# A change to a kernel

A Trainium2 kernel in raw Bass. Each change is traced through the code before it is run; then its result is given, and at the end why.

## The inputs

From the reference program:

~~~python
kernel_name = 'mk_perceiver_d1_seqx_r8_1e314c'
~~~

The reference program's inputs, by name, type and shape:

~~~text
x: float32 [1, 128, 512]
ctx_4096: float32 [1, 2048, 512]
L0_xattn_Wq: float32 [512, 512]
L0_xattn_Wk: float32 [512, 128]
L0_xattn_Wv: float32 [512, 128]
L0_xattn_Wo: float32 [512, 512]
L0_attn_in_proj_w: float32 [18560, 512]
L0_attn_conv_w: float32 [10240, 1, 4]
L0_attn_conv_b: float32 [10240]
L0_attn_dt_bias: float32 [128]
L0_attn_D: float32 [128]
L0_attn_norm_w: float32 [8192]
L0_attn_out_proj_w: float32 [512, 8192]
L0_ffn_W_gate: float32 [512, 8]
L0_ffn_b_gate: float32 [8]
L0_ffn_W_e: float32 [8, 512, 512]
L0_ffn_b_e: float32 [8, 512]
~~~

## The kernel

This version passes the check below. Parts that the changes do not touch are left out, as marked.

~~~python
from contextlib import ExitStack
import concourse.bass as bass
from concourse import mybir
F32 = mybir.dt.float32
BF16 = mybir.dt.bfloat16
F32R = mybir.dt.float32r
ALU = mybir.AluOpType
ACT = mybir.ActivationFunctionType
AX = mybir.AxisListType
P = 128
DM = 512
KC = DM // P
SK = 2048
HD = 16
KVH = 8
REP = 4
# ... lines 17 to 27 stand in the diff
QN = 2
SBANKS = (4, 5, 7)
def score_bank(s, b):
    return SBANKS[(b + 2 * s) % 3]
NG = 8
GH = 16
GB = 8
HB = GB // 2
TAPS = 4
GROUP = GB * P
NPAR = 8
DT_MIN, DT_MAX = 0.001, 100.0
NE = 8
EPS = 1e-5
# ... lines 42 to 46 left out
def build(nc, d):
    ctx = ExitStack()
    with ctx:
        def sb(name, shape, dt=F32):
            return ctx.enter_context(nc.sbuf_tensor(name, shape, dt))
        def sem(name):
            return ctx.enter_context(nc.semaphore(name))
        res = sb("res", [P, DM])
        xn = sb("xn", [P, DM])
        xT = sb("xT", [P, KC, P])
        cst = sb("cst", [P, C_END])
        identb = sb("identb", [P, P], BF16)
        warm = xT[:, 0:2].rearrange("p k n -> p (k n)").bitcast(BF16)
        par = sb("par", [P, NG + 3, GB * NPAR])
        par_v = par[:, :, :].rearrange("p n (b c) -> p n b c", c=NPAR)
        cpar = sb("cpar", [P, GB, NPAR])
        wdt = sb("wdt", [P, KC, P])
        wgate = sb("wgate", [P, KC, NE])
        dtb = sb("dtb", [P, P])
        bgate = sb("bgate", [P, NE])
        dt = sb("dt", [P, P])
        dA = sb("dA", [P, P])
        cscol = sb("cscol", [P, P])
        sqs = sb("sqs", [P, P])
        small = sb("small", [P, 160])
        be_raw = sb("be_raw", [P, DM])
        be_hl = sb("be_hl", [P, DM], F32R)
        sel = sb("sel", [P, NE, P], F32R)
        ps = ctx.enter_context(nc.psum_tensor("ps", [P, 8, 512], F32))
# ... lines 76 to 79 left out
        lower = cst[:, C_LT:C_LT + NE * NE].rearrange("p (e j) -> p e j", e=NE)
        stats = small[:, 0:6]
        mean = small[:, 6:7]
        mv2 = small[:, 6:8]
        vareps = small[:, 8:9]
        rstd = small[:, 9:10]
        neghalf = small[:, 10:11]
        ones1 = small[:, 11:12]
        gvar = small[:, 12:13]
        grstd = small[:, 13:14]
        mx = small[:, 16:24]
        nm = small[:, 24:28]
        mparts = small[:, 28:32].bitcast(BF16).rearrange("p (r c) -> p r c", c=2)
        rden = small[:, 32:64]
# ... lines 94 to 100 stand in the diff
            wg = early.enter_context(nc.sbuf_tensor("wg", [P, GB, KC, P], F32))
            wx = early.enter_context(nc.sbuf_tensor("wx", [P, GB, KC, P], F32))
            A = early.enter_context(nc.sbuf_tensor("arena_a", [P, 20480], F32))
        wo_l = sb("wo_low", [P, GB, DM], F32R)
        yw_h = sb("yw_high", [P, GB, P], F32R)
        yw_l = sb("yw_low", [P, GB, P], F32R)
        weg_h = sb("we_high_g", [P, 2, KC, DM], F32R)
        wex_h = sb("we_high_x", [P, 2, KC, DM], F32R)
        wo_h = sb("wo_high", [P, GB, DM], F32R)
        with ExitStack() as early:
            we = early.enter_context(nc.sbuf_tensor("we", [P, NE, KC, DM], F32))
        we_l = sb("we_low", [P, NE, KC, DM], F32R)
        x_h, x_l = yw_h[:, 0:KC], yw_l[:, 0:KC]
        weo_h = wo_h[:, :, :].rearrange("p (s k) n -> p s k n", s=2)
        wel_h = wo_l[:, :, :].rearrange("p (s k) n -> p s k n", s=2)
        e_high = [(wex_h, weg_h, weo_h, wel_h)[p // 2][:, p % 2] for p in range(NE)]
        wc_v = wo[:, :].rearrange("p (b k f) -> p b k f", b=GB, k=KC)
        wo_v = wo[:, :].rearrange("p (b n) -> p b n", b=GB)
        def carve(arena, sizes):
            at, out = 0, []
            for n in sizes:
                out.append(arena[:, at:at + n])
                at += n
            assert at <= arena.shape[1], (at, arena.shape)
            return out
        woa_s, pvs_s, pb_s, _, ctx_s = carve(A, [KC * DM, KVH * 512, 8 * 512, 2048, 4 * KC * 512])
        ctxT = ctx_s.rearrange("p (t k n) -> p t k n", t=4, k=KC)
# ... lines 128 to 142 stand in the diff
        otok = wq_s[:, 1024:1024 + DM]
        (xs_s, xdt_s, em_s, xd_s, yg_s, yw_s, cb_s, csd_s, dif_s) = carve(
            B, [1024, 1024, 2048, 1024, 1024, 1024, 1024, 2048, 2048])
        xs = xs_s.rearrange("p (b n) -> p b n", b=GB)
        xdt = xdt_s.rearrange("p (h n) -> p h n", h=GH)
        em = em_s.rearrange("p (c h n) -> p c h n", c=4, h=4)
        xd = xd_s.rearrange("p (b n) -> p b n", b=GB)
        yg = yg_s.rearrange("p (b n) -> p b n", b=GB)
        sq = yw_s.rearrange("p (n b) -> p n b", b=GB)
        bt = bc[:, 0:1024].rearrange("p (g n) -> p g n", g=NG)
        ct = bc[:, 1024:2048].rearrange("p (g n) -> p g n", g=NG)
        cbm = cb_s.rearrange("p (g n) -> p g n", g=NG)
        z, nz, ez, ez1, lnz, dz, rz = (em_s[:, n * P:(n + 1) * P] for n in range(7))
        csrow = em_s[:, 7 * P:8 * P]
        csd_v, dif = (x.rearrange("p (c h n) -> p c h n", c=4, h=4) for x in (csd_s, dif_s))
        re_ = B[:, 0:4 * DM].rearrange("p (b n) -> p b n", b=4)
        cmp1 = yg_s[:, 0:64].rearrange("p (e j) -> p e j", e=NE)
        cmp2 = yg_s[:, 64:128].rearrange("p (e j) -> p e j", e=NE)
        ld_x, ld_cst, ld_wq, ld_wk, ld_wv, ld_woa = map(sem, ["ld_x", "ld_cst", "ld_wq", "ld_wk", "ld_wv", "ld_woa"])
        ld_ctx = [sem(f"ld_ctx{t}") for t in range(4)]
        ld_par, ld_wdt, ld_wx, ld_wg, ld_wo, ld_be = map(
            sem, ["ld_par", "ld_wdt", "ld_wx", "ld_wg", "ld_wo", "ld_be"])
        ld_we, ld_we0, ld_we12 = sem("ld_we"), sem("ld_we0"), sem("ld_we12")
        be_high, be_ready, wol_last = sem("be_high"), sem("be_ready"), sem("wol_last")
        cs_stored, ld_cs0, ld_cs, cst_psum = map(sem, ["cs_stored", "ld_cs0", "ld_cs", "cst_psum"])
        ld_kq = [sem(f"ld_kq{s}") for s in range(SLOTS)]
        ld_kq_early, ld_ctx0 = sem("ld_kq_early"), [sem("ld_ctx0a"), sem("ld_ctx0b")]
        warm_set = sem("warm_set")
        stored = sem("stored")
# ... lines 172 to 178 stand in the diff
        scores, probs, pv_groups, pv_saved = map(sem, ["scores", "probs", "pv_groups", "pv_saved"])
        combined, comb_copied, otr, onorm, ot_psum, ot_copied, attn_psum, attn_added = map(
            sem, ["combined", "comb_copied", "otr", "onorm", "ot_psum", "ot_copied", "attn_psum", "attn_added"])
        dt_psum, dt_step, dt_act = map(sem, ["dt_psum", "dt_step", "dt_act"])
        proj_psum, tap_done, conv_step, silu_done, cpar_set = map(
            sem, ["proj_psum", "tap_done", "conv_step", "silu_done", "cpar_set"])
        cb_psum, cb_ready, cs_psum, cs_step, differences, clamped, decay_done, em_ready = map(
            sem, ["cb_psum", "cb_ready", "cs_psum", "cs_step", "differences", "clamped", "decay_done", "em_ready"])
        xtok_psum, xdt_ready, xd_ready, gate_psum, sg_done, y_psum, u_done, yg_ready = map(
            sem, ["xtok_psum", "xdt_ready", "xd_ready", "gate_psum", "sg_done", "y_psum", "u_done", "yg_ready"])
        sq_done, sqs_ready, ss_psum, gvar_ready, grstd_ready, o_psum, o_added = map(
            sem, ["sq_done", "sqs_ready", "ss_psum", "gvar_ready", "grstd_ready", "o_psum", "o_added"])
        woh_ready, wol_ready, ywh_ready, ywl_ready = map(sem, ["woh_ready", "wol_ready", "ywh_ready", "ywl_ready"])
        weh_ready, wel_ready, x_parts = map(sem, ["weh_ready", "wel_ready", "x_parts"])
# ... lines 193 to 200 stand in the diff
            sp.dma_start(wk, d["wk"]).then_inc(ld_wk, 16)
            for n in range(2):
                sp.dma_start(ctxT[:, 0, 2 * n:2 * n + 2], d["ctx"][0][:, 2 * n:2 * n + 2]).then_inc(ld_ctx0[n], 16)
            sp.dma_start(res[:], d["x"]).then_inc(ld_x, 16)
            sp.dma_start(ctxT[:, 1], d["ctx"][1]).then_inc(ld_ctx[1], 16)
            sp.dma_start(cst[:], d["cst"]).then_inc(ld_cst, 16)
            sp.dma_start(wq, d["wq"]).then_inc(ld_wq, 16)
            for t in range(2, 4):
                sp.dma_start(ctxT[:, t], d["ctx"][t]).then_inc(ld_ctx[t], 16)
            sp.dma_start(wv, d["wv"]).then_inc(ld_wv, 16)
# ... lines 211 to 244 stand in the diff
            sp.dma_start(woa, d["woa"]).then_inc(ld_woa, 16)
            sp.dma_start(wdt[:], d["wdt"]).then_inc(ld_wdt, 16)
            sp.dma_start(wgate[:], d["wgate"]).then_inc(ld_wdt, 16)
            sp.dma_start(wg[:], d["wbc"][0]).then_inc(ld_wg, 16)
            def load_expert(e, done):
                sp.dma_start(we[:, e], d["we"][e]).then_inc(done, 16)
# ... lines 251 to 258 stand in the diff
                    sp.dma_start(wx[:], d["wx"][0]).then_inc(ld_wx, 16)
                load_expert(i, ld_we)
            sp.wait_ge(proj_psum, 2)
            sp.dma_start(wg[:], d["wg"][0]).then_inc(ld_wg, 16)
            def load_cs(g):
                sp.dma_start(csd_s, d["cs"][bass.ds(g, 1)].to_broadcast([P, GH * P])).then_inc(ld_cs, 16)
            sp.wait_ge(cs_step, 1)
            sp.dma_start(d["cs"].rearrange("g (h n) -> (g h) n", h=GH), csrow).then_inc(cs_stored, 16)
            sp.wait_ge(cs_stored, 16)
            sp.dma_start(dif_s, d["cs"][0:1].to_broadcast([P, GH * P])).then_inc(ld_cs0, 16)
            load_cs(1)
            sp.wait_ge(proj_psum, 4)
            sp.dma_start(wo_v, d["wout"][0]).then_inc(ld_wo, 16)
            def reload(g, first=False, last=False, rows=True):
# ... lines 273 to 280 left out
                if rows and not last:
# ... lines 282 to 286 left out
                                 ).then_inc(ld_wg, 16)
            reload(0, first=True)
            load_expert(0, ld_we0)
            with sp.Fori(1, NG - 2) as g:
                reload(g)
            reload(NG - 2, rows=False)
            reload(NG - 1, last=True)
            for e in range(1, SLOTS):
                load_expert(e, ld_we12)
            for h in range(2):
                sp.wait_ge(e_added, NE + h)
                sp.dma_start(d["out"][:, DM // 2 * h:DM // 2 * (h + 1)],
                             res[:, DM // 2 * h:DM // 2 * (h + 1)]).then_inc(stored, 16)
            sp.wait_ge(stored, 32)
# ... lines 301 to 307 stand in the diff
            for n, (what, value) in enumerate(fills):
                if n:
                    pool.wait_ge(const_set, n)
                if n == 2:
                    rstd_of(0)
                pool.memset(what, value).then_inc(const_set, 1)
            def v_slot(i, s):
                pool.tensor_copy(vw[:, s, :, 0:HD], vall[:, :, i, :]).then_inc(vslot_ready, 1)
# ... lines 316 to 324 stand in the diff
                                 ).then_inc(cpar_set, 1)
            pool.wait_ge(ld_par, 48)
            def skip_term(g, first=False):
                pool.wait_ge(silu_done, g * 2 + 6)
                if not first:
                    pool.wait_ge(yg_ready, g * 2)
                dcol = par[:, bass.ds(g + 2, 1), :].rearrange("p o (b c) -> p (o b) c", c=NPAR)[:, :, 5:6]
                pool.tensor_tensor(xd, xs, dcol.to_broadcast([P, GB, P]), ALU.mult).then_inc(xd_ready, 1)
            def decay_differences(g, first=False):
                if first:
                    pool.wait_ge(ld_cs0, 16)
                else:
                    pool.wait_ge(ld_cs, g * 16)
                rows = dif if first else csd_v
                for c in range(4):
                    if not first:
                        pool.wait_ge(clamped, g * 4 + (c - 3))
                    pool.tensor_tensor(dif[:, c], rows[:, c], cscol[:, bass.ds(g * GH + 4 * c, 4)].unsqueeze(2)
                                       .to_broadcast([P, 4, P]), ALU.subtract).then_inc(differences, 1)
            def weights_low(g, q):
                pool.wait_ge(woh_ready, g * 4 + (q + 1))
                pool.tensor_tensor(wo_l[:, 2 * q:2 * q + 2], wo_v[:, 2 * q:2 * q + 2],
                                   wo_h[:, 2 * q:2 * q + 2], ALU.subtract).then_inc(wol_ready, 1)
# ... lines 348 to 361 left out
                conv_params(g + 3)
                if not first:
                    group_rstd(g - 1)
                weights_low(g, 0)
            pool.wait_ge(cs_step, 2)
            decay_differences(0, first=True)
            group(0, first=True)
            group(1)
            with pool.Fori(2, NG - 1) as g:
                group(g)
            group(NG - 1, last=True)
            weights_low(NG - 1, 1)
            group_rstd(NG - 1)
# ... lines 375 to 397 stand in the diff
                act.activation(pvs[:, bass.ds(i, 1)].rearrange("p o n -> p (o n)"), ps[:, 6, :],
                               ACT.Copy).then_inc(pv_saved, 1)
            def attend(i, s, first=False, last=False):
                for b in range(NKB):
                    if b == 4 and not first:
                        save_pv(i - 1)
                    if b == NKB - 1 and not last:
                        take_maxima(i + 1, (s + 1) % SLOTS)
                    act.wait_ge(scores, i * NKB + b + 1)
                    if not first or b >= 8:
# ... lines 408 to 413 stand in the diff
                    attend(t * 3 + (1 + u), (1 + u) % SLOTS)
            attend(KVH - 1, (KVH - 1) % SLOTS, last=True)
            save_pv(KVH - 1)
            act.wait_ge(xt_psum, 2)
            act.activation(xT[:, 2:4], ps[:, 5, 0:2 * P].rearrange("p (k n) -> p k n", k=2),
                           ACT.Copy).then_inc(xt_half, 1)
            act.wait_ge(dt_step, 2)
            act.activation(ez, nz, ACT.Exp).then_inc(dt_act, 1)
            act.wait_ge(dt_step, 3)
            act.activation(lnz, ez1, ACT.Ln).then_inc(dt_act, 1)
            def take(n, h, banks, cp):
                act.wait_ge(proj_psum, n * 2 + h + 1)
                for b in range(HB):
# ... lines 427 to 443 left out
            def weights_high(g, qs):
                act.wait_ge(ld_wo, g * 16 + 32)
                for q in qs:
                    act.activation(wo_h[:, 2 * q:2 * q + 2], wo_v[:, 2 * q:2 * q + 2],
                                   ACT.Copy).then_inc(woh_ready, 1)
            def operand_high(g):
                act.wait_ge(cpar_set, g + 1)
                for h in range(2):
                    act.wait_ge(yg_ready, g * 2 + h + 1)
                    for b in range(HB * h, HB * h + HB):
                        last = act.activation(yw_h[:, b], yg[:, b], ACT.Copy, scale=cpar[:, b, 6:7])
# ... lines 455 to 467 left out
            def expert_high(p):
                e = ORDER[p]
                for h in range(2):
                    act.activation(e_high[p][:, 2 * h:2 * h + 2], we[:, e, 2 * h:2 * h + 2],
                                   ACT.Copy).then_inc(weh_ready, 1)
            def group(g, first=False, last=False):
# ... lines 474 to 483 left out
                if last:
                    act.wait_ge(ld_we, 16 * (NE - SLOTS))
# ... lines 486 to 511 left out
            act.activation(x_h, ps[:, 6, :].rearrange("p (k n) -> p k n", k=KC), ACT.Copy).then_inc(x_parts, 1)
# ... lines 513 to 515 left out
            def relu(p, cols=slice(0, DM), h=0):
# ... lines 517 to 520 left out
                act.activation(re_[:, p % 4, cols], ps[:, E_BANK[p] + h, cols], ACT.Relu,
# ... lines 522 to 525 left out
            for h in range(2):
                relu(NE - 1, cols=halves[h], h=h)
        @block.vector
        def _(dve):
            def layer_norm(n):
                dve.bn_stats(stats, res[:]).then_inc(ln_step, 1)
                dve.wait_ge(ln_step, n * 4 + 1)
                dve.bn_aggr(mv2, stats).then_inc(ln_step, 1)
                dve.wait_ge(ln_step, n * 4 + 2)
                dve.tensor_scalar(vareps, small[:, 7:8], EPS, None, ALU.add).then_inc(ln_step, 1)
                dve.wait_ge(rstd_ready, n + 1)
                dve.tensor_scalar(xn[:], res[:], mean, rstd, ALU.subtract, ALU.mult).then_inc(ln_step, 1)
            def take_transposed(n, bank):
                dve.wait_ge(xt_psum, n + 1)
                dve.tensor_copy(xT[:], ps[:, bank, :].rearrange("p (k n) -> p k n", k=KC)).then_inc(xt_copied, 1)
            dve.memset(xT[:, 0:2], 0.0).then_inc(warm_set, 1)
            dve.wait_ge(ld_x, 16)
            layer_norm(0)
# ... lines 544 to 558 stand in the diff
            dve.tensor_tensor(be_hl[BLO:BROWS, :], be_raw[BLO:BROWS, :], be_hl[BLO:BROWS, :],
                              ALU.subtract).then_inc(be_ready, 1)
            def maxima(i, first=False):
                for c in range(8):
                    dve.wait_ge(row_scores, i * 8 + c + 1)
                    dve.tensor_reduce(mx[:, c:c + 1], ps[:, 2 * (c % 2):2 * (c % 2) + 2, :],
                                      AX.XY, ALU.max).then_inc(row_maxed, 1)
                dve.wait_ge(row_maxed, i * 8 + 8)
                dve.tensor_reduce(nm, mx.rearrange("p (c r) -> p r c", c=2), AX.X, ALU.max,
                                  negate=True).then_inc(m_step, 1)
                dve.wait_ge(m_step, i * 3 + 1)
                if not first:
                    dve.wait_ge(m_rows, i)
                dve.tensor_copy(mparts[:, :, 0], nm).then_inc(m_step, 1)
                dve.wait_ge(m_step, i * 3 + 2)
                dve.tensor_tensor(mparts[:, :, 1], nm, mparts[:, :, 0], ALU.subtract).then_inc(m_step, 1)
            maxima(0, first=True)
            with dve.Fori(1, KVH) as i:
# ... lines 577 to 594 left out
            normalize(by_kv[0], tokens[:, :, :, 0:HD], rden0, tokens[:, :, :, HD:HD + 1], 0)
            take_features(0, slice(0, 2))
            normalize(by_kv[1][:, :, 0:3], tokens[:, :, 0:3, 0:HD], rden1, tokens[:, :, 0:3, HD:HD + 1], 1)
            take_features(1, slice(2, 3))
            last_head = ps[:, 3, 0:P].rearrange("p (r c) -> p r c", r=REP)
            normalize(otok[:, 448:512].rearrange("p (r c) -> p r c", r=REP), last_head[:, :, 0:HD],
                      rden[:, 28:32].unsqueeze(2), last_head[:, :, HD:HD + 1], 2)
            take_features(2, slice(3, 4))
# ... lines 603 to 657 left out
            def gated(g, first=False):
# ... lines 659 to 662 left out
                for h in range(2):
                    at = slice(HB * h, HB * h + HB)
                    dve.wait_ge(y_psum, g * 2 + h + 1)
                    dve.tensor_tensor(yg[:, at], ps[:, 4 + h, :].rearrange("p (b n) -> p b n", b=HB),
                                      xd[:, at], ALU.add).then_inc(u_done, 1)
                    dve.wait_ge(u_done, g * 2 + h + 1)
                    dve.tensor_tensor(yg[:, at], yg[:, at], ps[:, 2 + h, :].rearrange("p (b n) -> p b n", b=HB),
# ... lines 670 to 675 left out
            def operand_low(g):
                for h in range(2):
                    dve.wait_ge(ywh_ready, g * 2 + h + 1)
                    for b in range(HB * h, HB * h + HB):
                        last = dve.scalar_tensor_tensor(yw_l[:, b], yg[:, b], cpar[:, b, 6:7], yw_h[:, b],
                                                        ALU.mult, ALU.subtract)
                    last.then_inc(ywl_ready, 1)
            def weights_low(g, q):
                dve.wait_ge(woh_ready, g * 4 + q + 1)
                at = slice(2 * q, 2 * q + 2)
                dve.tensor_tensor(wo_l[:, at], wo_v[:, at], wo_h[:, at], ALU.subtract).then_inc(wol_last, 1)
            def expert_low(p, hs=(0, 1)):
                e = ORDER[p]
                for h in hs:
                    dve.wait_ge(weh_ready, p * 2 + h + 1)
                    dve.tensor_tensor(we_l[:, e, 2 * h:2 * h + 2], we[:, e, 2 * h:2 * h + 2],
                                      e_high[p][:, 2 * h:2 * h + 2], ALU.subtract).then_inc(wel_ready, 1)
# ... lines 693 to 746 left out
            dve.tensor_tensor(x_l, ps[:, 6, :].rearrange("p (k n) -> p k n", k=KC), x_h,
                              ALU.subtract).then_inc(x_parts, 1)
# ... lines 749 to 765 left out
            def add_expert(p, cols=slice(0, DM), h=0):
# ... lines 767 to 769 left out
                dve.tensor_tensor(res[:, cols], res[:, cols], re_[:, p % 4, cols], ALU.add).then_inc(e_added, 1)
# ... lines 771 to 776 left out
            for h in range(2):
                add_expert(NE - 1, cols=halves[h], h=h)
        @block.tensor
        def _(pe):
            steady = cst[:, 0:256].bitcast(BF16)
            def keep_warm(n, bank):
                for _ in range(n):
                    pe.matmul(ps[:, bank, :], identb[:], steady, start=True, stop=True)
            def transpose_xn(n, src, bank, half=None):
                for k in range(KC):
                    at = P * k
                    if half is not None and k >= 2:
                        bank, at = half, P * (k - 2)
                    last = pe.transpose(ps[:, bank, at:at + P], src[:, P * k:P * k + P], ident)
                last.then_inc(xt_psum, 1)
            def project_k(t, ks=range(KC)):
# ... lines 793 to 798 left out
                if ks[-1] == KC - 1:
                    last.then_inc(qk_psum, 1)
# ... lines 801 to 815 left out
                                     start=k == 0, stop=k == KC - 1)
            last.then_inc(qk_psum, 1)
            for t in range(QN, 4):
                project_k(t)
            pe.wait_ge(ld_wv, 16)
            def project_v(t, b):
                if b == 0 and t >= 2:
                    pe.wait_ge(v_copied, t - 1)
                for k in range(KC):
                    last = pe.matmul(ps[:, 4 + t % 2, P * b:P * b + P], ctxT[:, t, k, P * b:P * b + P],
                                     wv[:, k], start=k == 0, stop=k == KC - 1)
                if b == 3:
                    last.then_inc(v_psum, 1)
            def rows(i, s, c, first=False):
# ... lines 830 to 856 stand in the diff
                    pe.wait_ge(vslot_ready, i + 1)
                for j in range(4):
# ... lines 859 to 873 stand in the diff
                columns(i, s, 5)
                rows(i + 1, after, 4)
                columns(i, s, 6)
                rows(i + 1, after, 5)
                product(i, s, 0)
                columns(i, s, 7)
                columns(i, s, 8)
                rows(i + 1, after, 6)
                columns(i, s, 9)
                columns(i, s, 10)
                rows(i + 1, after, 7)
                columns(i, s, 11)
                product(i, s, 1)
                columns(i, s, 12)
                columns(i, s, 13)
# ... lines 889 to 894 stand in the diff
                    rows(i + 2, (s + 2) % SLOTS, 1)
                pe.wait_ge(probs, i * NKB + 14)
                maxima_to_rows(i + 1, s)
                product(i, s, 2)
                if turns is not None:
                    rows(i + 2, (s + 2) % SLOTS, 2)
            def quarter(i, s, grp, filler=None):
                columns(i, s, 4 * grp)
                columns(i, s, 4 * grp + 1)
                if grp in (1, 2):
                    product(i, s, grp - 1)
                elif grp == 0:
                    product(i - 1, (s + 2) % SLOTS, 3)
                if filler is not None:
                    filler(0)
                columns(i, s, 4 * grp + 2)
# ... lines 911 to 917 stand in the diff
                    project_v(n_v // 4, n_v % 4)
# ... lines 919 to 938 stand in the diff
                                            - (KQ_LOADS - KQ_REST) * ((u + 2) % SLOTS == 0))
                    head_rest(t * 3 + u, u, turns)
                    head_start(t * 3 + (u + 1), (u + 1) % SLOTS)
            head_rest(KVH - 2, (KVH - 2) % SLOTS)
            def combine(f, js):
                pe.wait_ge(pv_saved, 4 * f + js[-1] + 1)
                for j in js:
                    last = pe.matmul(ps[32 * j:32 * j + 32, (0, 3)[f], :], comb, pvs[:, 4 * f + j],
                                     start=True, stop=True, tile_position=(0, 32 * j))
                last.then_inc(combined, 1)
            def by_token(f, n):
                pe.wait_ge(comb_copied, f + 1)
                if f:
# ... lines 952 to 955 left out
            def last_by_token():
                pe.wait_ge(pv_saved, KVH)
                for r in range(REP):
                    last = pe.matmul(ps[:, 3, 32 * r:32 * r + 32], pvs[:, KVH - 1, P * r:P * r + P], comb,
# ... lines 960 to 972 left out
            i, s = KVH - 1, (KVH - 1) % SLOTS
            pe.wait_ge(row_maxed, 8 * KVH)
# ... lines 975 to 985 left out
            product(i, s, 3)
# ... lines 987 to 993 left out
            transpose_xn(1, xn, 6, half=5)
# ... lines 995 to 1001 left out
            def project(w, banks, done, halves=(0, 1)):
                for b in range(HB * halves[0], HB * halves[-1] + HB):
# ... lines 1004 to 1006 left out
                    if b % HB == HB - 1:
                        last.then_inc(done, 1)
# ... lines 1009 to 1016 left out
            def out_proj(g, first=False, last_group=False):
                if not first:
                    pe.wait_ge(o_added, g)
                for n in range(3):
                    for b in range(GB):
# ... lines 1022 to 1027 left out
                        elif n == 2 and b % 2 == 0:
# ... lines 1029 to 1043 left out
            def group(g, first=False, second=False):
# ... lines 1045 to 1075 left out
                for b in range(GB):
                    for o in range(2):
                        h = 2 * b + o
                        last = pe.matmul(ps[64 * o:64 * o + 64, 4 + b // HB, P * (b % HB):P * (b % HB) + P],
                                         xdt[:, h], em[:, h // 4, h % 4], start=True, stop=True,
                                         tile_position=(0, 64 * o))
# ... lines 1082 to 1090 left out
            def bias(p, bank, cols=slice(0, DM)):
                pe.matmul(ps[:, bank, cols], sel[:, ORDER[p]], be_hl[:, cols], start=True, stop=False)
# ... lines 1093 to 1100 left out
            def expert(p, bank, cols=slice(0, DM), h=0):
                e = ORDER[p]
                if p >= 6:
                    pe.wait_ge(r_ready, p - 5 + h)
                    bias(p, bank, cols)
                for n in range(3):
                    for k in range(KC):
# ... lines 1108 to 1111 left out
                        w = we_l[:, e, k, cols] if n == 2 else e_high[p][:, k, cols]
                        if p == 0 and k == 0 and n < 2:
                            pe.wait_ge(x_parts, n + 1)
                        last = pe.matmul(ps[:, bank, cols], (x_l if n == 1 else x_h)[:, k], w,
# ... lines 1116 to 1124 left out
            for h in range(2):
                expert(NE - 1, E_BANK[NE - 1] + h, cols=halves[h], h=h)
def kernel(x, ctx_4096, L0_xattn_Wq, L0_xattn_Wk, L0_xattn_Wv, L0_xattn_Wo, L0_attn_in_proj_w,
# ... lines 1128 to 1142 left out
    cst[:, C_COMB:C_COMB + HD] = (i % 32)[:, None] == np.arange(HD)[None, :]
    cst[:, C_COMB + HD:C_COMB + 32] = ((i % 32) == HD)[:, None]
# ... lines 1145 to 1148 left out
    a["x"] = np.asarray(x).reshape(P, DM)
    a["ctx"] = np.asarray(ctx_4096).reshape(4, 512, KC, P).transpose(0, 3, 2, 1)
    wq = np.asarray(L0_xattn_Wq).reshape(DM, KVH, REP, HD).transpose(0, 2, 1, 3).reshape(DM, DM)
# ... lines 1152 to 1156 left out
    def blocks(rows):
        return rows.reshape(-1, GB, P, KC, P).transpose(0, 4, 1, 3, 2)
# ... lines 1159 to 1162 left out
    a["wout"] = np.asarray(L0_attn_out_proj_w).reshape(DM, NG, GB, P).transpose(1, 3, 2, 0)
    cols = np.zeros((P, NG + 3, GB, NPAR), f)
    order = list(range(NG, NG + 2)) + list(range(NG))
    cols[:, :NG + 2, :, 0:TAPS] = np.asarray(L0_attn_conv_w).reshape(NG + 2, GB, P, TAPS).transpose(2, 0, 1, 3)[:, order]
    cols[:, :NG + 2, :, 4] = np.asarray(L0_attn_conv_b).reshape(NG + 2, GB, P).transpose(2, 0, 1)[:, order]
    cols[:, 2:NG + 2, :, 5] = np.repeat(np.asarray(L0_attn_D), 64).reshape(NG, GB, P).transpose(2, 0, 1)
    cols[:, 3:, :, 6] = np.asarray(L0_attn_norm_w).reshape(NG, GB, P).transpose(2, 0, 1)
    a["par"] = cols.reshape(P, NG + 3, GB * NPAR)
# ... lines 1171 to 1173 left out
    a["we"] = np.asarray(L0_ffn_W_e).reshape(NE, KC, P, DM).transpose(0, 2, 1, 3)
    a["be"] = np.asarray(L0_ffn_b_e).reshape(NE, DM)
# ... lines 1176 to 1182 left out
    d["out"] = nc.dram_tensor("out", (1, P, DM), F32, kind="ExternalOutput").ap().rearrange("a b c -> (a b) c")
# ... lines 1184 to 1186 left out
~~~

## The check

Each version is built for the chip and then run in the instruction-level simulator with its race detector on. The run must end, and the outputs must be finite and agree with the reference within bounds. A version can fail by a data race, a semaphore race, a deadlock, NaN or inf, wrong values, a read of memory that it has not written, or a refusal by the build. The simulator fills memory that was never written with NaN and refuses most reads of bytes that still belong to an earlier tile.

## Change 1, to the kernel above

~~~diff
--- before.py
+++ after.py
@@ -17,11 +17,16 @@
 NKB = SK // P
 KCOLS, QCOLS = SK, REP * P
 SLOTS = 3
-PAIRS = [(0, 0), (0, 1), (0, 2), (1, 0), (1, 1), (2, 0)]
-KROWS = HD * len(PAIRS)
-MROWS = 2
+EVEN = SK // 2
+HALF = EVEN + QCOLS
+PART = SK + QCOLS
+K_PART, Q_PART = (0, 1, 0), (0, 0, 1)
+ROWS_AT = (0, HD, 2 * HD + 2)
+TROWS = 3 * HD + 2
+TB = 64
+MAT, MROWS = 32, 2
 WARM = 9
-KQ_LOADS = 12 * 16
+KQ_LOADS = 10 * 16
 KQ_EARLY = 12 * 16
 KQ_REST = 6 * 16
 SCALE = float(HD) ** -0.5
@@ -94,7 +99,9 @@
         lg = small[:, 64:72]
         rank = small[:, 72:80]
         wsel = small[:, 80:88]
-        B = sb("arena_b", [P, 12288])
+        with ExitStack() as early:
+            kqp = early.enter_context(nc.sbuf_tensor("kqp", [P, 2 * PART + SLOTS * HALF], F32R))
+        B = sb("arena_b", [P, 14336])
         with ExitStack() as early:
             wo = early.enter_context(nc.sbuf_tensor("wo", [P, GB * DM], F32))
             bc = early.enter_context(nc.sbuf_tensor("bc", [P, 2048], F32))
@@ -128,15 +135,23 @@
         woa = woa_s.rearrange("p (k n) -> p k n", k=KC)
         pvs = pvs_s.rearrange("p (h n) -> p h n", h=KVH)
         pb = pb_s.rearrange("p (b n) -> p b n", b=8)
-        resid = pb_s[:, 0:KCOLS + QCOLS]
-        (wq_s, wk_s, wv_s, sp_s, kq_s, vw_s) = carve(
-            B, [KC * DM, KC * P, KC * P, 3 * (KCOLS + QCOLS) // 2, SLOTS * (KCOLS + QCOLS) // 2,
-                SLOTS * NKB * 32])
+        (_, wq_s, wk_s, wv_s, vw_s) = carve(
+            B, [2 * PART + SLOTS * HALF, KC * DM, KC * P, KC * P, SLOTS * NKB * 32])
         wq = wq_s.rearrange("p (k n) -> p k n", k=KC)
         wk = wk_s.rearrange("p (k n) -> p k n", k=KC)
         wv = wv_s.rearrange("p (k n) -> p k n", k=KC)
-        parts = sp_s.bitcast(BF16).rearrange("p (c n) -> p c n", c=3)
-        kq = kq_s.bitcast(BF16).rearrange("p (s n) -> p s n", s=SLOTS)
+        parts = kqp[:, 0:2 * PART].rearrange("p (c n) -> p c n", c=2)
+        kq = kqp[:, 2 * PART:].rearrange("p (s n) -> p s n", s=SLOTS)
+        def by_parity(ap):
+            return ap.rearrange("p (k q c) -> p k q c", k=2, q=2)
+        def part_of(c, t):
+            if t is None:
+                return parts[:, c, EVEN:HALF]
+            at = PART * c + 2 * P * t
+            return kqp[:, at:at + 2 * HALF].rearrange("p (q n) -> p q n", q=2)[:, :, 0:2 * P].rearrange(
+                "p q (k c) -> p k q c", c=P)
+        def projected(t, bank):
+            return ps[:, bank, :] if t is None else by_parity(ps[:, bank, :])
         vall = bc[:, :].rearrange("p (b h c) -> p b h c", b=NKB, h=KVH)
         vw = vw_s.rearrange("p (s b c) -> p s b c", s=SLOTS, b=NKB)
         csb = wq_s[:, 0:2 * 512].rearrange("p (f n) -> p f n", f=2)
@@ -172,7 +187,8 @@
         const_set, ident_set = sem("const_set"), sem("ident_set")
         ln_step, rstd_ready, xt_psum, xt_copied, xt_half = map(
             sem, ["ln_step", "rstd_ready", "xt_psum", "xt_copied", "xt_half"])
-        qk_psum, part1, residual, part2, part3 = map(sem, ["qk_psum", "part1", "residual", "part2", "part3"])
+        qk_psum, part1, part2, m_spread, m_cleared = map(
+            sem, ["qk_psum", "part1", "part2", "m_spread", "m_cleared"])
         v_psum, v_copied, vslot_ready = map(sem, ["v_psum", "v_copied", "vslot_ready"])
         row_scores, row_maxed, m_step, m_rows, m_copied = map(
             sem, ["row_scores", "row_maxed", "m_step", "m_rows", "m_copied"])
@@ -193,8 +209,8 @@
         lg_psum, gate_step, e_psum, r_ready, e_added = map(
             sem, ["lg_psum", "gate_step", "e_psum", "r_ready", "e_added"])
         halves = (slice(0, DM // 2), slice(DM // 2, DM))
-        chunks = [(slice(512 * n, 512 * n + 512), n) for n in range(4)]
-        chunks.insert(QN, (slice(KCOLS, KCOLS + QCOLS), 7))
+        chunks = [(n, n) for n in range(4)]
+        chunks.insert(QN, (None, 7))
         block = ctx.enter_context(nc.Block())
         @block.sync
         def _(sp):
@@ -211,34 +227,37 @@
             sp.wait_ge(const_set, 1)
             for at in (0, BLO):
                 sp.dma_start(be_raw[at:at + NE, :], d["be"]).then_inc(ld_be, 16)
-            def stack(i, cols, n, first, count, same, done):
-                s = i % SLOTS
-                rows = slice(HD * i, HD * i + HD)
-                for c in range(count):
-                    part = first if same else first + c
-                    sp.dma_start(kq[HD * (n + c):HD * (n + c + 1), s, cols],
-                                 parts[rows, part, cols]).then_inc(done, 16)
-            def stack_q(i, done):
-                for n, count in ((0, 3), (3, 2), (5, 1)):
-                    stack(i, slice(KCOLS, KCOLS + QCOLS), n, 0, count, same=False, done=done)
-            def stack_k(i, done, cols=slice(0, KCOLS)):
-                for n, part in ((0, 0), (3, 1), (5, 2)):
-                    stack(i, cols, n, part, 3 - part, same=True, done=done)
+            def stack(i, tile, n, cols, part, done):
+                at = EVEN * tile
+                sp.dma_start(kq[TB * tile + ROWS_AT[n]:TB * tile + ROWS_AT[n] + HD, i % SLOTS,
+                                cols.start - at:cols.stop - at].bitcast(F32),
+                             parts[HD * i:HD * i + HD, part, cols].bitcast(F32)).then_inc(done, 16)
+            def stack_q(i, done, ns=range(3)):
+                for tile in range(2):
+                    for n in ns:
+                        stack(i, tile, n, slice(EVEN, HALF), Q_PART[n], done)
+            def stack_k(i, done, half=None, ns=range(3)):
+                for tile in range(2):
+                    at = HALF * tile
+                    cols = slice(at, at + EVEN) if half is None else slice(at + 512 * half, at + 512 * half + 512)
+                    for n in ns:
+                        stack(i, tile, n, cols, K_PART[n], done)
+            def stack_both(i, done):
+                for tile in range(2):
+                    stack(i, tile, 0, slice(EVEN * tile, EVEN * tile + HALF), 0, done)
             sp.wait_ge(part1, QN)
             sp.wait_ge(part2, QN)
-            sp.wait_ge(part3, QN)
-            stack_k(0, ld_kq_early, slice(0, KCOLS // 2))
+            stack_k(0, ld_kq_early, half=0)
             sp.wait_ge(part1, QN + 1)
             sp.wait_ge(part2, QN + 1)
-            sp.wait_ge(part3, QN + 1)
             stack_q(0, ld_kq_early)
             sp.wait_ge(part1, 5)
             sp.wait_ge(part2, 5)
-            sp.wait_ge(part3, 5)
-            stack_k(0, ld_kq[0], slice(KCOLS // 2, KCOLS))
+            stack_k(0, ld_kq[0], half=1)
             for i in range(1, SLOTS):
-                stack_q(i, ld_kq[i])
-                stack_k(i, ld_kq[i])
+                stack_both(i, ld_kq[i])
+                stack_q(i, ld_kq[i], ns=(1, 2))
+                stack_k(i, ld_kq[i], ns=(1, 2))
             sp.dma_start(par[:], d["par"]).then_inc(ld_par, 16)
             sp.dma_start(dtb[:], d["dtb"].to_broadcast([P, P])).then_inc(ld_par, 16)
             sp.dma_start(bgate[:], d["bgate"].to_broadcast([P, NE])).then_inc(ld_par, 16)
@@ -251,8 +270,9 @@
             sp.wait_ge(v_psum, 4)
             for i in range(SLOTS, KVH):
                 sp.wait_ge(scores, NKB * (i - 2))
-                stack_q(i, ld_kq[i % SLOTS])
-                stack_k(i, ld_kq[i % SLOTS])
+                stack_both(i, ld_kq[i % SLOTS])
+                stack_q(i, ld_kq[i % SLOTS], ns=(1, 2))
+                stack_k(i, ld_kq[i % SLOTS], ns=(1, 2))
                 if i == SLOTS:
                     sp.dma_start(wc_v, d["wbc"][1]).then_inc(ld_wo, 16)
                 if i == SLOTS + 1:
@@ -301,7 +321,9 @@
         @block.gpsimd
         def _(pool):
             fills = [(be_raw[:], 0.0), (neghalf, -0.5), (ones1, 1.0), (vw[:, :, :, HD:32], 1.0)]
-            fills += [(kq[KROWS:KROWS + MROWS, s, 0:KCOLS], 1.0) for s in range(SLOTS)]
+            ma, mb = slice(MAT, MAT + MROWS), slice(TB + MAT, TB + MAT + MROWS)
+            fills += [(kq[ma, :, 0:EVEN], 1.0), (kq[ma, :, EVEN:HALF], 0.0),
+                      (kq[mb, :, QCOLS:HALF], 1.0), (kq[mb, :, 0:QCOLS], 0.0)]
             def rstd_of(n):
                 pool.wait_ge(ln_step, n * 4 + 3)
                 pool.tensor_tensor(rstd, vareps, neghalf, ALU.pow).then_inc(rstd_ready, 1)
@@ -316,9 +338,22 @@
             pool.wait_ge(v_copied, 4)
             for i in range(SLOTS):
                 v_slot(i, i)
-            for i in range(SLOTS, KVH):
-                pool.wait_ge(pv_groups, 4 * (i - SLOTS) + 4)
-                v_slot(i, i % SLOTS)
+            def maxima_to_odd(i):
+                s = i % SLOTS
+                pool.wait_ge(m_copied, i + 1)
+                pool.tensor_copy(kq[mb, s, 0:QCOLS], kq[ma, s, EVEN:HALF]).then_inc(m_spread, 1)
+            def clear_maxima(i, s):
+                if i:
+                    pool.wait_ge(scores, NKB * i)
+                pool.memset(kq[ma, s, EVEN:HALF], 0.0).then_inc(m_cleared, 1)
+                pool.memset(kq[mb, s, 0:QCOLS], 0.0).then_inc(m_cleared, 1)
+            for i in range(KVH):
+                maxima_to_odd(i)
+                if i + 2 < KVH:
+                    clear_maxima(i, (i + 2) % SLOTS)
+                if i and i + 2 < KVH:
+                    pool.wait_ge(pv_groups, 4 * i)
+                    v_slot(i + 2, (i + 2) % SLOTS)
             rstd_of(1)
             def conv_params(n):
                 pool.tensor_copy(cpar[:], par[:, bass.ds(n, 1), :].rearrange("p o (b c) -> p (o b) c", c=NPAR)
@@ -375,23 +410,21 @@
             rstd_of(2)
         @block.scalar
         def _(act):
-            def second_part(n):
-                act.wait_ge(residual, n + 1)
-                act.activation(parts[:, 1, chunks[n][0]], resid[:, chunks[n][0]], ACT.Copy).then_inc(part2, 1)
             for n in range(5):
                 act.wait_ge(qk_psum, n + 1)
-                act.activation(parts[:, 0, chunks[n][0]], ps[:, chunks[n][1], :], ACT.Copy).then_inc(part1, 1)
-                second_part(n)
+                act.activation(part_of(0, chunks[n][0]), projected(*chunks[n]), ACT.Copy).then_inc(part1, 1)
             act.wait_ge(ld_be, 32)
             act.activation(be_hl[:], be_raw[:], ACT.Copy).then_inc(be_high, 1)
-            for t in range(4):
+            def take_values(t):
                 act.wait_ge(v_psum, t + 1)
                 act.activation(vall[:, t * 4:t * 4 + 4], ps[:, 4 + t % 2, :].rearrange(
                     "p (b h c) -> p b h c", b=4, h=KVH), ACT.Copy).then_inc(v_copied, 1)
+            for t in range(3):
+                take_values(t)
             def take_maxima(i, s):
                 act.wait_ge(m_rows, i + 1)
-                act.activation(kq[KROWS:KROWS + MROWS, s, KCOLS:],
-                               ps[KROWS:KROWS + MROWS, score_bank((s + 2) % SLOTS, NKB), :],
+                act.activation(kq[MAT:MAT + MROWS, s, EVEN:HALF],
+                               ps[MAT:MAT + MROWS, score_bank((s + 2) % SLOTS, NKB), :],
                                ACT.Copy).then_inc(m_copied, 1)
             def save_pv(i):
                 act.wait_ge(pv_groups, i * 4 + 4)
@@ -408,6 +441,7 @@
                         act.wait_ge(pv_groups, i * 4 + b // 4 - 1)
                     act.activation(pb[:, b % 8], ps[:, score_bank(s, b), :], ACT.Exp, scale=SCALE).then_inc(probs, 1)
             take_maxima(0, 0)
+            take_values(3)
             attend(0, 0, first=True)
             with act.Fori(0, 2) as t:
                 for u in range(3):
@@ -544,15 +578,10 @@
             dve.wait_ge(ld_cst, 16)
             dve.tensor_copy(identb[:], ident).then_inc(ident_set, 1)
             take_transposed(0, 6)
-            def third_part(n):
-                dve.wait_ge(part2, n + 1)
-                dve.tensor_tensor(parts[:, 2, chunks[n][0]], resid[:, chunks[n][0]], parts[:, 1, chunks[n][0]],
-                                  ALU.subtract).then_inc(part3, 1)
             for n in range(5):
                 dve.wait_ge(part1, n + 1)
-                dve.tensor_tensor(resid[:, chunks[n][0]], ps[:, chunks[n][1], :], parts[:, 0, chunks[n][0]],
-                                  ALU.subtract).then_inc(residual, 1)
-                third_part(n)
+                dve.tensor_tensor(part_of(1, chunks[n][0]), projected(*chunks[n]), part_of(0, chunks[n][0]),
+                                  ALU.subtract).then_inc(part2, 1)
             dve.tensor_copy(sel[:], cst[:, C_SEL:C_SEL + NE].unsqueeze(2).to_broadcast([P, NE, P])
                             ).then_inc(be_ready, 1)
             dve.wait_ge(be_high, 1)
@@ -830,27 +859,36 @@
                 if not first:
                     pe.wait_ge(row_maxed, i * 8 + c - 1)
                 r, half = c % REP, c // REP
-                for j in range(2):
-                    at = 1024 * half + 512 * j
-                    last = pe.matmul(ps[:, 2 * (c % 2) + j, :], kq[0:KROWS, s, KCOLS + P * r:KCOLS + P * r + P],
-                                     kq[0:KROWS, s, at:at + 512], start=True, stop=True)
+                pe.matmul(ps[:, 2 * (c % 2), :], kq[0:TROWS, s, EVEN + P * r:EVEN + P * r + P],
+                          kq[0:TROWS, s, 512 * half:512 * half + 512], start=True, stop=True)
+                last = pe.matmul(ps[:, 2 * (c % 2) + 1, :], kq[TB:TB + TROWS, s, P * r:P * r + P],
+                                 kq[TB:TB + TROWS, s, QCOLS + 512 * half:QCOLS + 512 * half + 512],
+                                 start=True, stop=True)
                 last.then_inc(row_scores, 1)
             def maxima_to_rows(i, s):
                 pe.wait_ge(m_step, i * 3 + 3)
                 bank = score_bank(s, NKB)
                 for r in range(REP):
-                    last = pe.matmul(ps[KROWS:KROWS + MROWS, bank, P * r:P * r + P], mparts[:, r], identb[:],
-                                     start=True, stop=True, tile_position=(0, KROWS))
+                    last = pe.matmul(ps[MAT:MAT + MROWS, bank, P * r:P * r + P], mparts[:, r], identb[:],
+                                     start=True, stop=True, tile_position=(0, MAT))
                 last.then_inc(m_rows, 1)
             def columns(i, s, b, first=False):
                 if b == 0:
                     pe.wait_ge(m_copied, i + 1)
+                elif b == 1:
+                    pe.wait_ge(m_spread, i + 1)
                 if b > 2:
                     pe.wait_ge(probs, i * NKB + (b - 2))
                 elif b < 2 and not first:
                     pe.wait_ge(probs, i * NKB + (b - 1))
-                pe.matmul(ps[:, score_bank(s, b), :], kq[0:KROWS + MROWS, s, P * b:P * b + P],
-                          kq[0:KROWS + MROWS, s, KCOLS:], start=True, stop=True).then_inc(scores, 1)
+                half = P * (b // 2)
+                if b % 2:
+                    keys = kq[TB:TB + TROWS, s, QCOLS + half:QCOLS + half + P]
+                    queries = kq[TB:TB + TROWS, s, 0:QCOLS]
+                else:
+                    keys = kq[0:TROWS, s, half:half + P]
+                    queries = kq[0:TROWS, s, EVEN:HALF]
+                pe.matmul(ps[:, score_bank(s, b), :], keys, queries, start=True, stop=True).then_inc(scores, 1)
             def product(i, s, grp):
                 pe.wait_ge(probs, i * NKB + (4 * grp + 4 if grp else 5))
                 if grp == 0:
@@ -859,15 +897,13 @@
                     last = pe.matmul(ps[32 * j:32 * j + 32, 6, :], vw[:, s, 4 * grp + j], pb[:, (4 * grp + j) % 8],
                                      start=grp == 0, stop=grp == 3, tile_position=(0, 32 * j))
                 last.then_inc(pv_groups, 1)
-            def head_start(i, s, first=False, ahead=True):
-                columns(i, s, 0, first)
-                columns(i, s, 1, first)
-                columns(i, s, 2, first)
-                if ahead:
-                    rows(i + 1, (s + 1) % SLOTS, 3)
-                columns(i, s, 3, first)
-                if not first:
-                    product(i - 1, (s + 2) % SLOTS, 3)
+            def head_start(i, s):
+                columns(i, s, 0)
+                columns(i, s, 1)
+                columns(i, s, 2)
+                rows(i + 1, (s + 1) % SLOTS, 3)
+                columns(i, s, 3)
+                product(i - 1, (s + 2) % SLOTS, 3)
             def head_rest(i, s, turns=None):
                 after = (s + 1) % SLOTS
                 columns(i, s, 4)
@@ -889,6 +925,7 @@
                 columns(i, s, 14)
                 if turns is not None:
                     pe.wait_ge(ld_kq[(s + 2) % SLOTS], turns)
+                    pe.wait_ge(m_cleared, i * 2 + 2)
                     rows(i + 2, (s + 2) % SLOTS, 0)
                 columns(i, s, 15)
                 if turns is not None:
@@ -911,7 +948,7 @@
                 columns(i, s, 4 * grp + 3)
                 if grp == 3:
                     product(i, s, 2)
-            pe.wait_ge(const_set, 7)
+            pe.wait_ge(const_set, 8)
             n_v = 0
             for c in range(8):
                 while n_v < (3 + c if c < 4 else 4 + c):
@@ -919,20 +956,26 @@
                     n_v += 1
                 if c == 0:
                     pe.wait_ge(ld_kq_early, KQ_EARLY)
-                    pe.wait_ge(residual, 5)
+                    pe.wait_ge(part2, 5)
                 if c == 4:
                     pe.wait_ge(ld_kq[0], KQ_REST)
                 rows(0, 0, c, first=c < 2)
-            for n in range(n_v, NKB):
+            for n in range(n_v, NKB - 1):
                 project_v(n // 4, n % 4)
             pe.wait_ge(ld_kq[1], KQ_LOADS)
             rows(1, 1, 0)
+            pe.wait_ge(ident_set, 1)
+            maxima_to_rows(0, SLOTS - 1)
+            project_v(3, 3)
+            pe.wait_ge(v_copied, 3)
+            columns(0, 0, 0, first=True)
             rows(1, 1, 1)
+            pe.wait_ge(v_copied, 4)
+            columns(0, 0, 1, first=True)
+            columns(0, 0, 2, first=True)
             rows(1, 1, 2)
-            pe.wait_ge(ident_set, 1)
-            pe.wait_ge(v_copied, 4)
-            maxima_to_rows(0, SLOTS - 1)
-            head_start(0, 0, first=True)
+            columns(0, 0, 3, first=True)
+            rows(1, 1, 3)
             with pe.Fori(0, 2) as t:
                 for u in range(3):
                     turns = t * KQ_LOADS + (KQ_LOADS * ((u + 2) // SLOTS + 1)
~~~

### Trace

1. The diff, in order.
 - Constants: PAIRS and KROWS go. EVEN=1024, HALF=1536, PART=2560, TROWS=50, TB=64, MAT=32 and KQ_LOADS=160 come in.
 - Memory: `kqp` [P, 9728] F32R is laid under B, and B grows to 14336 columns. `resid` goes, and `part_of` and `projected` split key blocks by parity.
 - Semaphores: `residual` and `part3` go; `m_spread` and `m_cleared` come in.
 - SP: `stack*` write two row groups of kq, at partitions 0 and 64.
 - Pool: eight fills, `maxima_to_odd`, `clear_maxima`, and `v_slot` moved into the loop.
 - ACT and DVE: two parts instead of three; `take_maxima(0, 0)` comes before the fourth `take_values`.
 - PE: `rows`, `columns` and `maxima_to_rows` use new operands, `const_set` is awaited at 8, and the start is reordered.

2. Carving. 9728+2048+512+512+1536 = 14336, exactly B. `kqp` is released before B is taken, as `wo`/`wo_low` already do, so it covers B's first 9728 columns. The largest `part_of` slice starts at 2560+768 and ends at 6400, inside `kqp`.

3. Does the space fit? Bytes per partition:
 - res, xn, xT 6144; identb 256; par 2816; cpar 256; wdt 2048; wgate 128; dtb 512; bgate 32; dt, dA, cscol, sqs 2048; small 640; be_raw, be_hl 4096; sel 4096. Sum 23072.
 - B is 57344.
 - wo, bc, wg, wx and A are 16384+8192+16384+16384+81920 = 139264. The later overlay, 73728+65536, gives the same.
 - Total 219680 plus cst, whose C_END is left out but is at least 256 columns (1024 bytes).

 The Trainium skill (SBUF) gives 229376 active bytes and about 212992 after a 16 KiB descriptor scratch. The earlier version needed 211488 plus cst, so at fewer than 376 columns it lay under 212992. The new total is under 229376 but over 212992. Whether the builder keeps that scratch when every printed DMA comes from SP is not shown. This stays open as a build risk.

4. Parity layout. `part_of` yields "p k q c" and `projected` yields "p k q c", so the orders agree. For t=1, blocks 4 and 6 go to columns 256 and 384, and blocks 5 and 7 to 1792 and 1920. `columns` b=6 reads `half`=384 in tile 0, which is block 6. b=5 reads 512+256 in tile 1, local column 256 of the odd keys, which is block 5. The match with `vw[:, s, b]` holds.

5. Stacking. Tile 0 holds keys at 0:1024 and queries at 1024:1536; tile 1 holds queries at 0:512 and keys at 512:1536. K_PART (0,1,0) against Q_PART (0,0,1) gives hi·hi, lo·hi and hi·lo. Rows 0:16, 16:32 and 34:50 are DMA data, and 32:34 are the maxima rows. `stack_both` in tile 1 copies columns 1024:2560 to 0:1536. Both DMA sides are bitcast to F32, so no cast is asked of an SP queue.

6. Are all 50 rows written before `rows(0,0,0)`? The fills cover rows 32:34 and 96:98 for every slot, and there are eight, which `pe.wait_ge(const_set, 8)` matches. Half-0 keys (6 DMAs) plus queries (6) give 192, equal to KQ_EARLY. The rest is 6 DMAs, 96. Nothing is unwritten.

7. Later load counts: 2+4+4 = 10 DMAs, 160. Head 2 (t=0,u=0) waits 160 on slot 2. Head 3 (u=1) waits 320-64 = 256 = 96+160. Head 4 waits 320, and head 5 (t=1,u=0) waits 320. Each is the full total of what has been issued.

8. Refill race? Head 3 overwrites slot 0 after `scores` 16, the last reader of head 0; its `rows` precede that on PE. The maxima rows are not in any DMA destination.

9. Clearing. Pool trip 0 clears slot 2, already zero. Trip 1 clears slot 0 after `scores` 16, and trip 5 clears slot 1 after 80. PE waits `m_cleared` i*2+2 before `rows(i+2, .., 0)`: 2, 4 ... 12, and exactly 12 increments exist. Can ACT overwrite before a clear lands? `take_maxima(i)` needs m_rows, which needs all rows of head i, which needed the clear. Pool's later copy into rows 96:98 is ordered through `m_copied` by that same chain. The clear also follows its own `maxima_to_odd` read, because `columns(i,s,1)` waits `m_spread` i+1 before scores can reach 16(i+1).

10. The value slots: head 3 at trip 1 waits pv_groups 4, head 7 at trip 5 waits 20. These equal the old 4*(j-3)+4. Group 3 of head i-1 is issued in `head_start(i)` and needs `m_spread` i+1, which Pool gives before waiting. No cycle appears; the last trip, i=7, only spreads.

11. The start. PE issues v blocks 0..14, then `rows(1,1,0)`, `maxima_to_rows(0,2)` into bank 7 and block 15. ACT copies t=0..2, takes the maxima, then copies t=3. `project_v(3,0)` needs v_copied 2, so it does not depend on the maxima. Column 0 uses bank 4 after v_copied 3 (t=2 read); column 1 uses bank 5 after 4. Column 2 uses bank 7 after m_copied 1. Pool's v_copied 4 is reached before it must give `m_spread` 1, which column 1 awaits. Column 3 waits probs 1, which column 0 feeds. `rows(1,1,1)` waits row_maxed 8. There is no circle.

12. Row tiles. PSUM notes warn of two row tiles writing one bank together. `rows` puts tile 0 in bank 0 or 2 and tile 64 in bank 1 or 3. Neighbouring `columns` lie in different banks, and b+3 returns to a bank only after `probs` b+1. Projection banks 0-3 and 7 are released by `part2` 5.

13. Maxima transport. The bank for i+1 is `score_bank(s,16)`, equal to that of b=13, and probs 14 releases it. Output partitions 32:34 match tile column 32. Pool's copy moves SBUF rows 32 to 96, no PSUM. The bf16 halves of the maximum lose nothing in F32R.

14. New operand types: Pool memset and copy on F32R, and F32R matmuls at row 64 with 50 rows. The Trainium skill does not say that these are refused; starts are multiples of 32. Moving widths are 512, one bank. The parity copies use three free dimensions.

15. Arena reuse. `csb` and `otok` move to B columns 9728-11264, over dead wq. The later xs, em, csd and dif lie over parts, kq and wq. The printed phase-two writers follow the attention sum, by which time these are spent.

16. Weighing. No race, stall or numerical fault follows from the printed lines. The riskiest new access is the clear and refill of the maxima rows, closed by `pe.wait_ge(m_cleared, i * 2 + 2)`. What remains is a build refusal over 8 KiB more SBUF or over F32R operands. The forecast is that it passes, with moderate confidence.

Verdict before the run: it passes the check (chance of passing: 66 in 100).

### Result

The version was refused by the build.

~~~text
AssertionError: memset: ap has dtype dt.float32r, which MEMSET cannot write (the compiler back end fails NEFF generation with NCC_IXCG864, an ISA check); memset a float32 bitcast of the access pattern instead, ap.bitcast(dt.float32), which fills it with the constant's float32 bits (a float32r matmul truncates the low 12 mantissa bits of whatever the tile holds)
  line 1227, in kernel: build(nc, d)
  line 321, in build: @block.gpsimd
  line 335, in _: pool.memset(what, value).then_inc(const_set, 1)
~~~

## Trying a fix

The message says that MEMSET cannot write a `float32r` access pattern and asks for a `float32` bitcast. Change 1 retypes `kq` as a view of `kqp`, declared `F32R`, where it used to be BF16. The `fills` loop first sets `be_raw`, `neghalf`, `ones1` and `vw`, all float32, and then meets `kq[ma, :, 0:EVEN]` in `pool.memset(what, value)`, the call that the traceback names. Step 14 listed this memset but took it as allowed. All four `kq` fills have the fault, and so do both memsets in `clear_maxima`, which the build had not reached. A repair must give MEMSET a float32 view of the same bytes while the matmuls keep `F32R`. Bitcasting these six operands does that; retyping `kqp` would change the new score matmuls.

~~~diff
--- before.py
+++ after.py
@@ -323,6 +323,6 @@
             fills = [(be_raw[:], 0.0), (neghalf, -0.5), (ones1, 1.0), (vw[:, :, :, HD:32], 1.0)]
             ma, mb = slice(MAT, MAT + MROWS), slice(TB + MAT, TB + MAT + MROWS)
-            fills += [(kq[ma, :, 0:EVEN], 1.0), (kq[ma, :, EVEN:HALF], 0.0),
-                      (kq[mb, :, QCOLS:HALF], 1.0), (kq[mb, :, 0:QCOLS], 0.0)]
+            fills += [(kq[ma, :, 0:EVEN].bitcast(F32), 1.0), (kq[ma, :, EVEN:HALF].bitcast(F32), 0.0),
+                      (kq[mb, :, QCOLS:HALF].bitcast(F32), 1.0), (kq[mb, :, 0:QCOLS].bitcast(F32), 0.0)]
             def rstd_of(n):
                 pool.wait_ge(ln_step, n * 4 + 3)
@@ -346,6 +346,6 @@
                 if i:
                     pool.wait_ge(scores, NKB * i)
-                pool.memset(kq[ma, s, EVEN:HALF], 0.0).then_inc(m_cleared, 1)
-                pool.memset(kq[mb, s, 0:QCOLS], 0.0).then_inc(m_cleared, 1)
+                pool.memset(kq[ma, s, EVEN:HALF].bitcast(F32), 0.0).then_inc(m_cleared, 1)
+                pool.memset(kq[mb, s, 0:QCOLS].bitcast(F32), 0.0).then_inc(m_cleared, 1)
             for i in range(KVH):
                 maxima_to_odd(i)
~~~

All six memsets now write float32 views, and 0.0 and 1.0 have no low mantissa bits for the float32r matmul to truncate. Addresses, the eight `const_set` increments and the twelve `m_cleared` increments stay as they were. The allocation line had been passed before the memset was built, so space is a smaller worry. A later refusal may still hide behind this one, over the `F32R` copy on Pool or the 50-row matmuls at partition 64. A pass is more likely than not. Chance of passing: 77 in 100.

The patched version failed with a data race.

~~~text
RaceCondition: Serialization hazard (Pool instruction with Q7 core 2 reading SBUF partitions 32-47 then Pool instruction with Q7 core 0 reading SBUF partitions 32-47): the earlier instruction is Pool instruction #17 and engine Pool is only synchronized with Pool instructions through #14 when the current instruction issues; two Q7 cores both reading, or both writing, the same 16 SBUF partitions at the same time can corrupt data and hang the Pool engine (seen on trn2 hardware). Make the Pool engine wait for the earlier instruction's completion before it issues the current one.
Earlier instruction:
I-273 :  PL TensorCopy out=[dt.float32@arena_b_set+13824:[[14336, 128], [32, 16], [1, 16]]] in=[dt.float32@bc_set+32:[[2048, 128], [128, 16], [1, 16]]]  update:S[vslot_ready]++1
Current instruction:
[cut]
~~~

### A second try, on top of the first

The first fault is gone: the build succeeded, and a Pool hazard that it hid now shows. The earlier instruction, writing `arena_b` at 13824 = 12800+1024 from `bc` at 32, is `v_slot(2, 2)`. The current one is cut; it is likely `maxima_to_odd(0)`, the next Pool instruction. `v_slot` starts at partition 0, so core 2 serves 32-47; a copy read from 32 uses core 0 there. `m_copied` does not depend on `vslot_ready`, so nothing orders them. Change 1 interleaved the two kinds. Each later `v_slot` meets the next `maxima_to_odd` likewise (writes clash at 96 too), and in trips 1 to 5 each `clear_maxima` meets the `v_slot` of the same trip, since `pv_groups` covers `m_spread` but not that trip's `m_cleared`. A repair must wait for completion at every switch; existing semaphores can supply it.

~~~diff
--- before.py
+++ after.py
@@ -339,4 +339,5 @@
             for i in range(SLOTS):
                 v_slot(i, i)
+            pool.wait_ge(vslot_ready, SLOTS)
             def maxima_to_odd(i):
                 s = i % SLOTS
@@ -354,5 +355,7 @@
                 if i and i + 2 < KVH:
                     pool.wait_ge(pv_groups, 4 * i)
+                    pool.wait_ge(m_cleared, 2 * i + 2)
                     v_slot(i + 2, (i + 2) % SLOTS)
+                    pool.wait_ge(vslot_ready, i + 3)
             rstd_of(1)
             def conv_params(n):
~~~

Three value copies precede the loop and one follows in each of trips 1 to 5, so `vslot_ready` reaches 3 and then i+3. Two clears a trip give `m_cleared` 2i+2. Every added wait is for Pool work already issued, so no cycle arises. The last fills are ordered before `v_slot(0, 0)` through `const_set` 8 and `v_copied`, and `rstd_of(1)` follows head 7, which needed `m_spread` 8. Faults later in the run could still appear. Chance of passing: 84 in 100.

The patched version passed the check.

The run confirms both parts together; no run tested each wait alone, and the patched version was not run on a chip. The patch cures both faults, keeps the change whole, and gives up only the overlap between the value copies and the maxima copies or clears next to them on Pool. The second forecast's "`rstd_of(1)` follows head 7" rests on left-out lines. The printed lines show no other place to mend.

## Why change 1 failed

The refusal follows the rule in the build's message: MEMSET needs a float32 view of a float32r tile. In the earlier kernel `kq` was a BF16 bitcast of `kq_s`, so its memset of `kq[KROWS:KROWS + MROWS, s, 0:KCOLS]` was legal.

The race has a second rule. In a Pool compute instruction the Q7 cores are counted from the operand's start partition, and the Trainium skill (GPSIMD Engine Reference) says that consecutive Pool instructions are no barrier between cores. Two instructions with different start partitions can thus put two cores on the same 16 partitions. Where both read there, or both write there, the earlier instruction has to complete first. Before the change, no printed Pool instruction after the fills started away from partition 0: the value copies stood in a row, all from partition 0, and ACT alone wrote the maxima rows. The fills of the `kq` rows, which did start elsewhere, were already separated by `pool.wait_ge(const_set, n)`.

On a chip. The build refuses this version, so no program exists and nothing reaches a chip.

The trace in hindsight. Step 14 went wrong. It named "Pool memset and copy on F32R" and took the memset as allowed. The printed code gave a warning: every printed memset of the passing kernel writes F32 or BF16. Step 5 noticed the bitcasts to F32 on the DMAs, which the memsets lacked. Step 16 did keep F32R operands as a refusal risk, but ranked it below a pass.

Step 3's doubt about space did not come true: the patched version keeps the same allocations.

The second fault slipped through steps 9, 10 and 13. Step 9 ordered the clears against the users of the same slot, step 10 moved the value copies between them by counting `pv_groups`, and step 13 noted only that the copy goes from row 32 to row 96. None compared start partitions. The bytes are disjoint, so a check of data alone finds nothing; the cores on partitions 32-47 and 96-111 still meet. Step 16 then named the clear and refill as the riskiest access and called it closed by a wait on PE. That wait does not hold back the value copy that follows the clears, since the `pv_groups` count for which that copy waits is reached by products that PE issues before the wait.

To carry over. When a buffer changes dtype to float32r, list every instruction that writes it, memsets included, and check each against that dtype. MEMSET cannot write a float32r access pattern; a float32 bitcast of it serves. When Pool instructions with different start partitions become neighbours, check which core serves each 16 partitions of each operand, and wait for completion where two cores would both read or both write the same 16, even on disjoint bytes.
